# A change to a kernel

A Trainium2 kernel in Tile. Each change is traced through the code before it is run; then its result is given, and at the end why.

## The kernel

This version passes the check below. Parts that the changes do not touch are left out, as marked.

~~~python
from contextlib import ExitStack
import concourse.bass as bass
import concourse.tile as tile
from concourse import mybir
from concourse.masks import make_identity
from concourse._compat import with_exitstack
F32 = mybir.dt.float32
F32R = mybir.dt.float32r
AF = mybir.ActivationFunctionType
ALU = mybir.AluOpType
AX = mybir.AxisListType
PSUM = bass.MemoryType.PSUM
DRAM = bass.MemoryType.DRAM
N = 512
D = 256
NW = 4
EPS = 1e-5
HID = 682
@with_exitstack
def tile_decoder(
    ctx: ExitStack,
    tc: tile.TileContext,
# ... lines 23 to 28 left out
):
    nc = tc.nc
    B = x.shape[0]
    const = ctx.enter_context(tc.tile_pool(name="const", bufs=1))
    ident = const.tile([128, 128], F32, name="ident")
    make_identity(nc, ident)
    nhalf = const.tile([128, 16], F32, name="nhalf")
    nc.vector.memset(nhalf, -0.5)
    drp = ctx.enter_context(tc.tile_pool(name="drp", bufs=2, space=DRAM))
    dr1 = ctx.enter_context(tc.tile_pool(name="dr1", bufs=1, space=DRAM))
    NL = f_w1.shape[0]
    xd = [[dr1.tile([N, D], F32, name=f"xd{s}_{b}") for b in range(B)] for s in range(2 * NL + 2)]
    def tok(a):
        return a.rearrange("(w p) d -> p w d", p=128)
    def mm(out_, a, b_, start, stop):
        nc.tensor.matmul(out_, a, b_, start=start, stop=stop)
    def mm3(out_, terms):
        n = len(terms)
        for i, (a, b_) in enumerate(terms):
            mm(out_, a, b_, i == 0, i == n - 1)
    def passes(ah, al, bh, bl):
        return [(ah, bh), (ah, bl), (al, bh)]
    def load_split(wp, stg, name, src, cols):
        h = wp.tile([128, 2, cols], F32R, name=name + "h", tag=name + "h")
        l = wp.tile([128, 2, cols], F32R, name=name + "l", tag=name + "l")
        v = src.rearrange("(c p) m -> p c m", p=128)
        for c in range(2):
            f = stg.tile([128, cols], F32, name="wst", tag="wst")
            nc.sync.dma_start(out=f, in_=v[:, c])
            nc.scalar.copy(h[:, c], f)
            nc.vector.tensor_tensor(l[:, c], f, h[:, c].bitcast(F32), ALU.subtract)
        return h, l
    def transpose_split(psp, tag, src, hi, lo):
        ps = psp.tile([128, 512], F32, name="trp", tag=tag)
        for w in range(NW):
            nc.tensor.transpose(ps[:, w * 128:(w + 1) * 128], src[:, w, :], ident)
        nc.scalar.copy(hi, ps)
        nc.vector.tensor_tensor(lo, ps, hi.bitcast(F32), ALU.subtract)
    def layer_norm(sp, y, o):
        st = sp.tile([128, NW, 6], F32, name="lnst", tag="lnst")
        mv = sp.tile([128, NW, 2], F32, name="lnmv", tag="lnmv")
        for w in range(NW):
            nc.vector.bn_stats(st[:, w], y[:, w])
            nc.vector.bn_aggr(mv[:, w], st[:, w])
        rstd_scale(sp, mv, y, o)
    def rstd_of(sp, mv):
        rs = sp.tile([128, NW], F32, name="lnrs", tag="lnrs")
        nc.gpsimd.tensor_scalar(rs, mv[:, :, 1], EPS, None, ALU.add)
        nc.gpsimd.tensor_tensor(rs, rs, nhalf[:, :NW], ALU.pow)
        return rs
    def rstd_scale(sp, mv, y, o):
        rs = rstd_of(sp, mv)
        for w in range(NW):
            nc.vector.tensor_scalar(
                o[:, w], y[:, w], mv[:, w, 0:1], rs[:, w:w + 1], ALU.subtract, ALU.mult
            )
    def attentions():
        with ExitStack() as es:
            wp = es.enter_context(tc.tile_pool(name="aw", bufs=1))
            stk = es.enter_context(tc.tile_pool(name="stk", bufs=1))
            stg = es.enter_context(tc.tile_pool(name="awst", bufs=1))
            p2 = es.enter_context(tc.tile_pool(name="ap2", bufs=2))
            p1 = es.enter_context(tc.tile_pool(name="ap1", bufs=1))
            ptp = es.enter_context(tc.tile_pool(name="ptp", bufs=8))
            sp = es.enter_context(tc.tile_pool(name="asm", bufs=3))
            ps_s = es.enter_context(tc.tile_pool(name="ps_s", bufs=2, space=PSUM))
            ps_t = es.enter_context(tc.tile_pool(name="ps_t", bufs=3, space=PSUM))
            ps_o = es.enter_context(tc.tile_pool(name="ps_o", bufs=1, space=PSUM))
            ps_m = es.enter_context(tc.tile_pool(name="ps_m", bufs=2, space=PSUM))
            cs = wp.tile([128, 2, N], F32, name="cs")
            nc.sync.dma_start(out=cs, in_=t_cs.rearrange("t p n -> p t n"))
            NST = 3
            ones = wp.tile([2, N], F32, name="ones")
            nc.vector.memset(ones, 1.0)
            Qst, Kst = [], []
            for i in range(NST):
                q = stk.tile([128, 4, N], F32R, name=f"Qst{i}")
                k = stk.tile([128, 4, N], F32R, name=f"Kst{i}")
# ... lines 107 to 116 left out
            for i in range(2):
                v = stk.tile([128, NW, 16, 32], F32, name=f"Vst{i}")
                nc.gpsimd.memset(v, 1.0)
                Vst.append(v)
            state = {"nst": 0, "nv": 0}
            def load_weights(kind):
                W = {}
                if kind == 0:
                    W["qk"] = load_split(wp, stg, "wqk", s_wqk, 512)
                    W["v"] = load_split(wp, stg, "wv", s_wv, 256)
                    W["p"] = load_split(wp, stg, "wp", s_wp, 256)
                else:
                    h = wp.tile([128, 2, 512], F32R, name="wqkh", tag="wqkh")
                    l = wp.tile([128, 2, 512], F32R, name="wqkl", tag="wqkl")
                    for j, src in enumerate((c_wq, c_wk)):
                        v = src.rearrange("(c p) m -> p c m", p=128)
                        f = stg.tile([128, 2, 256], F32, name="wst2", tag="wst")
                        nc.sync.dma_start(out=f, in_=v)
                        hh = h[:, :, j * 256:(j + 1) * 256]
                        nc.scalar.copy(hh, f)
                        nc.vector.tensor_tensor(
                            l[:, :, j * 256:(j + 1) * 256], f, hh.bitcast(F32), ALU.subtract
                        )
                    W["qk"] = (h, l)
                    W["v"] = load_split(wp, stg, "wv", c_wv, 256)
                    W["p"] = load_split(wp, stg, "wp", c_wo, 256)
                    bqk = wp.tile([128, 4], F32, name="bqk")
                    nc.sync.dma_start(out=bqk, in_=c_bqk)
                    W["bqk"] = bqk
                    bv = wp.tile([128, D], F32, name="bv")
                    nc.sync.dma_start(out=bv, in_=c_bv.to_broadcast([128, D]))
                    W["bv"] = bv
                    bo = wp.tile([128, D], F32, name="bo")
                    nc.sync.dma_start(out=bo, in_=c_bo.to_broadcast([128, D]))
                    W["bo"] = bo
                return W
            def from_dram_T(src, name):
                f = p1.tile([128, 2, N], F32, name="xTf", tag="xTf")
                nc.sync.dma_start(out=f, in_=src.rearrange("(c p) n -> p c n", p=128))
                h = p1.tile([128, 2, N], F32R, name=name + "h", tag=name + "h")
                l = p1.tile([128, 2, N], F32R, name=name + "l", tag=name + "l")
                nc.scalar.copy(h, f)
                nc.gpsimd.tensor_tensor(l, f, h.bitcast(F32), ALU.subtract)
                return h, l
            def proj_stage(kind, b, W):
                S = {}
                if kind == 0:
                    xh, xl = from_dram_T(xT[b], "xq")
                    kh, kl = xh, xl
                    xr = p2.tile([128, NW, D], F32, name="xr", tag="xr")
                    nc.sync.dma_start(out=xr, in_=tok(x[b]))
                    S["res"] = xr
                else:
                    kh, kl = from_dram_T(ctxT[b], "xk")
                    xh = p1.tile([128, 2, N], F32R, name="xqh", tag="xqh")
                    xl = p1.tile([128, 2, N], F32R, name="xql", tag="xql")
                    xr = p2.tile([128, NW, D], F32, name="xr", tag="xr")
                    nc.sync.dma_start(out=xr, in_=tok(xd[0][b]))
                    for c in range(2):
                        transpose_split(
                            ps_m, "m", xr[:, :, c * 128:(c + 1) * 128], xh[:, c], xl[:, c]
                        )
                    nc.gpsimd.tensor_tensor(
                        xr, xr, W["bo"].unsqueeze(1).to_broadcast([128, NW, D]), ALU.add
                    )
                    S["res"] = xr
                wh, wl = W["qk"]
                dh = []
                for j in range(2):
                    sh, sl = (xh, xl) if j == 0 else (kh, kl)
                    hi = p2.tile([128, 2, N], F32R, name="phi", tag="phi")
                    lo = p2.tile([128, 2, N], F32R, name="plo", tag="plo")
                    if kind == 0:
                        A = p1.tile([128, 2, N], F32, name="A", tag="A")
                        T2 = p1.tile([128, 2, N], F32, name="T2", tag="T2")
                    for e in range(2):
                        ps = ps_m.tile([128, N], F32, name="pqk", tag="m")
# ... lines 194 to 200 left out
                        else:
                            bb = W["bqk"][:, j * 2 + e:j * 2 + e + 1]
                            nc.scalar.activation(hi[:, e], ps, AF.Identity, bias=bb)
                            nc.vector.scalar_tensor_tensor(
                                lo[:, e], ps, bb, hi[:, e].bitcast(F32), ALU.add, ALU.subtract
                            )
                    if kind == 0:
# ... lines 208 to 215 left out
                        nc.scalar.copy(hi, A)
                        nc.vector.tensor_tensor(lo, A, hi.bitcast(F32), ALU.subtract)
                    d = drp.tile([16, 2, 8, 2, N], F32, name=f"dh{j}", tag=f"dh{j}")
# ... lines 219 to 223 left out
                    dh.append(d)
                S["stk"] = []
                S["dh"] = dh
                V = Vst[state["nv"] % 2]
                state["nv"] += 1
                vh, vl = W["v"]
                for w in range(NW):
                    ps = ps_m.tile([128, D], F32, name="pv", tag="m")
# ... lines 232 to 244 left out
                S["V"] = V
                S["OT"] = [None, None]
                return S
            def fill_stage(S, half):
                dh = S["dh"]
                if True:
                    i = state["nst"] % NST
                    state["nst"] += 1
                    Q, K = Qst[i], Kst[i]
                    for j, T in enumerate((Q, K)):
                        v = dh[j].rearrange(
                            "(hf g two) r i e n -> hf two (r i e) g n", hf=2, two=2
                        )[half]
                        for par in range(2):
                            r0 = par * 64
                            both, one = (r0 + 16, r0) if j == 0 else (r0, r0 + 32)
                            nc.sync.dma_start(
                                out=T[both:both + 32].bitcast(F32), in_=v[par, 0:32]
                            )
                            nc.sync.dma_start(
                                out=T[one:one + 16].bitcast(F32), in_=v[par, 0:16]
                            )
                    S["stk"].append((Q, K))
            def max_stage(S, half):
                Q, K = S["stk"][half]
                nm = sp.tile([128, NW, 8], F32, name="nm", tag="nm")
                for h8 in range(8):
                    g, par = divmod(h8, 2)
                    r = slice(par * 64, par * 64 + 62)
                    for qc in range(NW):
                        ps = ps_s.tile([128, N], F32, name="pss", tag="s")
                        mm(ps, Q[r, g, qc * 128:qc * 128 + 128], K[r, g, :], True, True)
                        nc.vector.tensor_reduce(
                            nm[:, qc, h8:h8 + 1], ps, AX.X, ALU.max, negate=True
                        )
                pm = ps_m.tile([8, N], F32, name="pm", tag="m")
                for qc in range(NW):
                    nc.tensor.transpose(pm[:, qc * 128:qc * 128 + 128], nm[:, qc, :], ident)
                mh = sp.tile([8, N], F32R, name="mh", tag="mh")
                ml = sp.tile([8, N], F32R, name="ml", tag="ml")
                nc.scalar.copy(mh, pm)
                nc.vector.tensor_tensor(ml, pm, mh.bitcast(F32), ALU.subtract)
                md = drp.tile([2, 8, N], F32, name="md", tag="md")
                nc.sync.dma_start(out=md[0], in_=mh.bitcast(F32))
                nc.sync.dma_start(out=md[1], in_=ml.bitcast(F32))
                for par in range(2):
                    nc.sync.dma_start(
                        out=Q[par * 64 + 62:par * 64 + 64].bitcast(F32),
                        in_=md.rearrange("r (g two) n -> two r g n", two=2)[par],
                    )
            def pv_stage(S, half, scale):
                Q, K = S["stk"][half]
                V = S["V"]
                od = drp.tile([2, 128, N], F32, name="od", tag="od")
                for gi in range(2):
                    po = ps_o.tile([128, N], F32, name="po", tag="o")
                    for kc in range(NW):
                        pts = []
                        for hh in range(4):
                            g, par = gi * 2 + hh // 2, hh % 2
                            r = slice(par * 64, par * 64 + 64)
                            ps = ps_t.tile([128, N], F32, name="pst", tag="t")
                            mm(ps, K[r, g, kc * 128:kc * 128 + 128], Q[r, g, :], True, True)
                            pt = ptp.tile([128, N], F32, name="pt", tag="pt")
                            nc.scalar.activation(pt, ps, AF.Exp, scale=scale)
                            pts.append(pt)
                        for hh in range(4):
                            head = half * 8 + gi * 4 + hh
                            mm(
                                po[hh * 32:hh * 32 + 32, :], V[:, kc, head, :], pts[hh],
                                kc == 0, kc == NW - 1,
                            )
                    ob = p2.tile([128, N], F32, name="ob", tag="ob")
                    nc.scalar.copy(ob, po)
                    nc.sync.dma_start(out=od[gi], in_=ob)
                odv = od.rearrange("g (h r) n -> (g h) r n", r=32)
                sm = sp.tile([128, 32], F32, name="sm", tag="sm")
                nc.sync.dma_start(
                    out=sm, in_=odv[:, 16].rearrange("h (j n) -> h j n", n=32)
                )
                OTr = p2.tile([128, N], F32, name="OTr", tag="OTr")
                nc.sync.dma_start(out=OTr, in_=odv[:, 0:16])
                rs = sp.tile([128, 32], F32, name="rs", tag="rs")
                nc.vector.reciprocal(rs, sm)
                rd = drp.tile([8, N], F32, name="rd", tag="rd")
                nc.sync.dma_start(out=rd.rearrange("h (j n) -> (h j) n", n=32), in_=rs)
                R = p2.tile([128, N], F32, name="R", tag="R")
                nc.sync.dma_start(
                    out=R, in_=rd.unsqueeze(1).to_broadcast([8, 16, N])
                )
                nc.gpsimd.tensor_tensor(OTr, OTr, R, ALU.mult)
                OTh = p2.tile([128, N], F32R, name="OTh", tag=f"OTh{half}")
                OTl = p2.tile([128, N], F32R, name="OTl", tag=f"OTl{half}")
                nc.scalar.copy(OTh, OTr)
                nc.vector.tensor_tensor(OTl, OTr, OTh.bitcast(F32), ALU.subtract)
                S["OT"][half] = (OTh, OTl)
            def end_stage(S, b, W):
                wh, wl = W["p"]
                y = S["res"]
                for w in range(NW):
                    ps = ps_m.tile([128, D], F32, name="pp", tag="m")
                    ts = slice(w * 128, w * 128 + 128)
                    t = []
                    for half in range(2):
                        oh, ol = S["OT"][half]
                        t += passes(oh[:, ts], ol[:, ts], wh[:, half], wl[:, half])
                    mm3(ps, t)
                    nc.vector.tensor_tensor(y[:, w], ps, S["res"][:, w], ALU.add)
                layer_norm(sp, y, y)
                nc.sync.dma_start(out=tok(xd[kind][b]), in_=y)
# ... lines 355 to 358 left out
            Ws = {0: load_weights(0)}
            St = {}
            def begin(i):
                kind, b = seq[i]
                if kind not in Ws:
                    Ws[kind] = load_weights(kind)
                St[i] = proj_stage(kind, b, Ws[kind])
            begin(0)
            fill_stage(St[0], 0)
            max_stage(St[0], 0)
            fill_stage(St[0], 1)
            max_stage(St[0], 1)
            for i in range(len(seq)):
                kind, b = seq[i]
                sc = 0.25 if kind == 0 else 1.0
                nxt = i + 1 < len(seq)
                late = nxt and seq[i + 1] == (1, 0) and B == 1
                if nxt and not late:
                    begin(i + 1)
                    fill_stage(St[i + 1], 0)
                pv_stage(St[i], 0, sc)
                if nxt and not late:
                    max_stage(St[i + 1], 0)
                    fill_stage(St[i + 1], 1)
                pv_stage(St[i], 1, sc)
                end_stage(St[i], b, Ws[kind])
                if late:
                    begin(i + 1)
                    fill_stage(St[i + 1], 0)
                    max_stage(St[i + 1], 0)
                    fill_stage(St[i + 1], 1)
                if nxt:
                    max_stage(St[i + 1], 1)
                del St[i]
    attentions()
    def local_attention(l):
        with ExitStack() as es:
            wp = es.enter_context(tc.tile_pool(name="lw", bufs=1))
            stg = es.enter_context(tc.tile_pool(name="lwst", bufs=2))
            p2 = es.enter_context(tc.tile_pool(name="lp2", bufs=2))
            p3 = es.enter_context(tc.tile_pool(name="lp3", bufs=3))
            sp = es.enter_context(tc.tile_pool(name="lsm", bufs=4))
            ps_m = es.enter_context(tc.tile_pool(name="lps_m", bufs=3, space=PSUM))
            ps_s = es.enter_context(tc.tile_pool(name="lps_s", bufs=2, space=PSUM))
            ps_t = es.enter_context(tc.tile_pool(name="lps_t", bufs=2, space=PSUM))
            ps_o = es.enter_context(tc.tile_pool(name="lps_o", bufs=1, space=PSUM))
            wqh, wql = load_split(wp, stg, "fwqkv", f_wqkv[l], 1536)
            woh = wp.tile([128, 4, D], F32R, name="fwoh")
            wol = wp.tile([128, 4, D], F32R, name="fwol")
            f = stg.tile([128, 4, D], F32, name="wst3", tag="wst")
# ... lines 409 to 411 left out
            mask = wp.tile([128, 2, 256], F32, name="mask")
            nc.sync.dma_start(out=mask, in_=t_mask.rearrange("t p n -> p t n"))
            xp = wp.tile([128, 4, NW, 64], F32, name="xp")
            nc.sync.dma_start(out=xp, in_=t_xp.rearrange("t (w p) d -> p t w d", p=128))
            qk = wp.tile([128, 4, 64], F32, name="qk")
# ... lines 417 to 428 left out
            for b in range(B):
                xs = p2.tile([128, NW, D], F32, name="xs", tag="xs")
                nc.sync.dma_start(out=xs, in_=tok(xd[1 + 2 * l][b]))
                x0h = p2.tile([128, N], F32R, name="x0h", tag="x0h")
                x0l = p2.tile([128, N], F32R, name="x0l", tag="x0l")
                x1h = p2.tile([128, N + 1], F32R, name="x1h", tag="x1h")
                x1l = p2.tile([128, N + 1], F32R, name="x1l", tag="x1l")
# ... lines 436 to 439 left out
                kTh = p2.tile([128, 4, N], F32R, name="kTh", tag="kTh")
                kTl = p2.tile([128, 4, N], F32R, name="kTl", tag="kTl")
                V = p2.tile([128, NW, N], F32, name="V", tag="V")
                for w in range(NW):
                    ts = slice(w * 128, w * 128 + 128)
                    qTh = p3.tile([128, 4, 128], F32R, name="qTh", tag="qTh")
                    qTl = p3.tile([128, 4, 128], F32R, name="qTl", tag="qTl")
                    for j in range(3):
                        ps = ps_m.tile([128, N], F32, name="pqkv", tag="m")
# ... lines 449 to 455 left out
                        sq = p2.tile([128, N], F32, name="sq", tag="sq")
                        nc.scalar.activation(sq, ps, AF.Square)
                        ss = sp.tile([128, 8], F32, name="ss", tag="ss")
# ... lines 459 to 462 left out
                        rn = sp.tile([128, 8], F32, name="rn", tag="rn")
                        nc.gpsimd.tensor_tensor(rn, ss, nhalf[:, :8], ALU.pow)
                        qn = p2.tile([128, 8, 64], F32, name="qn", tag="qn")
# ... lines 466 to 469 left out
                        T2 = p2.tile([128, 8, 64], F32, name="rT2", tag="rT2")
# ... lines 471 to 479 left out
                        T1 = p2.tile([128, 8, 64], F32, name="rT1", tag="rT1")
# ... lines 481 to 484 left out
                        pt = ps_t.tile([128, 4, 128], F32, name="ptr", tag="t")
# ... lines 486 to 496 left out
                    P = p2.tile([128, 8, 256], F32, name="P", tag="P")
                    sm = sp.tile([128, 8], F32, name="lsum", tag="lsum")
                    for h0 in (0, 1, 4, 5):
                        r = slice(h0 % 2 * 64, h0 % 2 * 64 + 64)
                        heads = (h0, h0 + 2)
                        ps = ps_s.tile([128, 2, 256], F32, name="pls", tag="s")
# ... lines 503 to 506 left out
                        ms = p3.tile([128, 2, 256], F32, name="ms", tag="ms")
                        n8 = sp.tile([128, 2], F32, name="n8", tag="n8")
# ... lines 509 to 520 left out
                    rs = sp.tile([128, 8], F32, name="lrs", tag="lrs")
# ... lines 522 to 527 left out
                    PT = p2.tile([128, 8, 2, 128], F32, name="PT", tag="PT")
                    for g in range(4):
                        pt = ps_t.tile([128, 2, 2, 128], F32, name="ptp", tag="t")
# ... lines 531 to 537 left out
                    po = ps_o.tile([128, 4, 128], F32, name="plo", tag="o")
# ... lines 539 to 547 left out
                    OTh = p2.tile([128, 4, 128], F32R, name="LOTh", tag="LOTh")
                    OTl = p2.tile([128, 4, 128], F32R, name="LOTl", tag="LOTl")
                    nc.scalar.copy(OTh, po)
                    nc.vector.tensor_tensor(OTl, po, OTh.bitcast(F32), ALU.subtract)
                    py = ps_m.tile([128, D], F32, name="py", tag="m")
# ... lines 553 to 558 left out
    def feed_forward(l):
        last = l == f_w1.shape[0] - 1
        with ExitStack() as es:
            wp = es.enter_context(tc.tile_pool(name="mw", bufs=1))
            stg = es.enter_context(tc.tile_pool(name="mwst", bufs=1))
            p2 = es.enter_context(tc.tile_pool(name="mp2", bufs=2))
            up = es.enter_context(tc.tile_pool(name="mup", bufs=2))
            sp = es.enter_context(tc.tile_pool(name="msm", bufs=4))
            ps_m = es.enter_context(tc.tile_pool(name="mps_m", bufs=2, space=PSUM))
            ps_g = es.enter_context(tc.tile_pool(name="mps_g", bufs=4, space=PSUM))
            ps_o = es.enter_context(tc.tile_pool(name="mps_o", bufs=2, space=PSUM))
            NC1 = 11 * 128
            w1h = wp.tile([128, 2, NC1], F32R, name="w1h")
            w1l = wp.tile([128, 2, NC1], F32R, name="w1l")
            w1f = stg.tile([128, 2, NC1], F32, name="w1f")
            gb = wp.tile([128, 2, 2], F32, name="gb")
            nc.sync.dma_start(out=gb[:, 0], in_=f_g[l].rearrange("(c p) -> p c", p=128))
            nc.sync.dma_start(out=gb[:, 1], in_=f_b[l].rearrange("(c p) -> p c", p=128))
            b1 = wp.tile([128, 11], F32, name="b1")
# ... lines 578 to 588 left out
            b2 = wp.tile([128, D], F32, name="b2")
# ... lines 590 to 597 left out
            pb = ps_m.tile([128, 11], F32, name="pb", tag="m")
# ... lines 599 to 604 left out
            b1e = wp.tile([128, 11], F32, name="b1e")
# ... lines 606 to 610 left out
            w2h = wp.tile([128, 6, D], F32R, name="w2h")
            w2l = wp.tile([128, 6, D], F32R, name="w2l")
            w2f = stg.tile([128, 6, D], F32, name="w2f")
# ... lines 614 to 622 left out
            for b in range(B):
                hs = p2.tile([128, NW, 128], F32, name="hs", tag="hs")
                nc.vector.memset(hs[0:1, 0], 0.0)
                src = xd[2 + 2 * l][b]
                xs = p2.tile([128, NW, D], F32, name="xs", tag="xs")
# ... lines 628 to 633 left out
                hn = p2.tile([128, 2, NW, 128], F32, name="hn", tag="hn")
                st = sp.tile([128, NW, 2, 6], F32, name="hst", tag="hst")
                mv = sp.tile([128, NW, 2], F32, name="hmv", tag="hmv")
# ... lines 637 to 647 left out
                hTh = p2.tile([128, 2, N], F32R, name="hTh", tag="hTh")
                hTl = p2.tile([128, 2, N], F32R, name="hTl", tag="hTl")
                for c in range(2):
                    transpose_split(ps_m, "m", hn[:, c], hTh[:, c], hTl[:, c])
                xb = p2.tile([128, NW, D], F32, name="xb", tag="xb")
# ... lines 653 to 655 left out
                U = []
                def w1_terms(j, m):
                    t = []
                    for c in range(2):
                        s = slice(j * 128, j * 128 + m)
                        t += passes(w1h[:, c, s], w1l[:, c, s], hTh[:, c], hTl[:, c])
                    return t
                for c in range(6):
                    rows = 128 if c < 5 else 42
                    if c < 5:
                        pa = ps_g.tile([128, N], F32, name="pa", tag="g")
                        mm3(pa, w1_terms(c, 128))
                        pg = ps_g.tile([128, N], F32, name="pg", tag="g")
                        mm3(pg, w1_terms(5 + c, 128))
                        gin, gbias, abias = pg, b1e[:, 5 + c:6 + c], b1e[:, c:c + 1]
                    else:
                        pa = ps_g.tile([128, N], F32, name="pat", tag="g")
# ... lines 673 to 675 left out
                    gg = p2.tile([128, N], F32, name="gg", tag="gg")
# ... lines 677 to 680 left out
                    uh = up.tile([128, N], F32R, name="uh", tag=f"uh{c}")
                    ul = up.tile([128, N], F32R, name="ul", tag=f"ul{c}")
# ... lines 683 to 687 left out
                if last:
                    x0 = p2.tile([128, NW, D], F32, name="x0", tag="x0")
                    nc.sync.dma_start(out=x0, in_=tok(xd[1][b]))
                    nc.gpsimd.tensor_tensor(xb, xb, x0, ALU.add)
                for w in range(NW):
                    ts = slice(w * 128, w * 128 + 128)
                    po = ps_o.tile([128, D], F32, name="po2", tag="o")
# ... lines 695 to 707 left out
def layout(inputs):
# ... lines 709 to 735 left out
    fr = np.tile(fr, (16, 1)).astype(np.float64)
    a["t_cs"] = np.stack([np.cos(fr), np.sin(fr)]).astype(np.float32)
    half = np.arange(0, 64, 2, dtype=np.float32)
# ... lines 739 to 741 left out
    sc = base[None, :] ** ((t - N // 2) / 64.0)[:, None].astype(np.float64)
# ... lines 743 to 753 left out
_ARGS = ["x", "xT", "ctxT", "s_wqk", "s_wv", "s_wp", "c_wq", "c_wk", "c_wv", "c_wo", "c_bqk",
         "c_bv", "c_bo", "f_wqkv", "f_qs", "f_ks", "f_wo", "f_g", "f_b", "f_w1", "f_b1", "f_w2",
         "f_b2", "t_cs", "t_xp", "t_mask"]
def kernel(**inputs):
# ... lines 758 to 762 left out
    for n in _ARGS:
        a = arrays[n]
        args.append(nc.dram_tensor(n, a.shape, mybir.dt.from_np(a.dtype), kind="ExternalInput").ap())
    o = nc.dram_tensor("out", arrays["x"].shape, F32, kind="ExternalOutput").ap()
# ... lines 767 to 771 left out
~~~

## The check

Each version is built for the chip and then run in the instruction-level simulator with its race detector on. The run must end, and the outputs must be finite and agree with the reference within bounds. A version can fail by a data race, a semaphore race, a deadlock, NaN or inf, wrong values, a read of memory that it has not written, or a refusal by the build. The simulator fills memory that was never written with NaN and refuses most reads of bytes that still belong to an earlier tile. Tile gives a tile its slot at its first write; tiles of one tag take their slots in the order in which the code first writes them, while other ready work may be reordered; a deadlock over slots is found when the kernel is built. The race detector takes semaphore waits and drains, with what follows from them, as order. Queue order serves between TensorE's matmuls and transposes, except in the row-tile case below; on another engine it does not order a compute instruction's write after an earlier compute instruction's read, whatever the distance. It also counts as data races, when nothing orders them, two engines on one PSUM bank and 32-partition quadrant, reads included; two matmuls from different row tiles of one tiling mode into one bank and quadrant; and two Pool instructions in which different Q7 cores both read or both write the same 16 partitions, the cores being counted from each operand's start partition. A wait on an engine's compute instruction covers its earlier compute instructions. Most reads of SBUF or PSUM bytes last written under another tensor's name are refused, padding included.

## Change 1, to the kernel above

~~~diff
--- before.py
+++ after.py
@@ -77,11 +77,23 @@
         nc.gpsimd.tensor_tensor(rs, rs, nhalf[:, :NW], ALU.pow)
         return rs
     def rstd_scale(sp, mv, y, o):
-        rs = rstd_of(sp, mv)
+        rstd_apply(rstd_of(sp, mv), mv, y, o)
+    def rstd_apply(rs, mv, y, o):
         for w in range(NW):
             nc.vector.tensor_scalar(
                 o[:, w], y[:, w], mv[:, w, 0:1], rs[:, w:w + 1], ALU.subtract, ALU.mult
             )
+    def merge(jobs):
+        items = []
+        for k, (g, n, t0, t1) in enumerate(jobs):
+            for j in range(n):
+                items.append((t0 + (t1 - t0) * (j + 0.5) / n, k, j))
+        items.sort()
+        for _, k, _ in items:
+            next(jobs[k][0], None)
+        for g, *_ in jobs:
+            for _ in g:
+                pass
     def attentions():
         with ExitStack() as es:
             wp = es.enter_context(tc.tile_pool(name="aw", bufs=1))
@@ -90,6 +102,7 @@
             p2 = es.enter_context(tc.tile_pool(name="ap2", bufs=2))
             p1 = es.enter_context(tc.tile_pool(name="ap1", bufs=1))
             ptp = es.enter_context(tc.tile_pool(name="ptp", bufs=8))
+            p3 = es.enter_context(tc.tile_pool(name="ap3", bufs=3))
             sp = es.enter_context(tc.tile_pool(name="asm", bufs=3))
             ps_s = es.enter_context(tc.tile_pool(name="ps_s", bufs=2, space=PSUM))
             ps_t = es.enter_context(tc.tile_pool(name="ps_t", bufs=3, space=PSUM))
@@ -118,7 +131,6 @@
                 v = stk.tile([128, NW, 16, 32], F32, name=f"Vst{i}")
                 nc.gpsimd.memset(v, 1.0)
                 Vst.append(v)
-            state = {"nst": 0, "nv": 0}
             def load_weights(kind):
                 W = {}
                 if kind == 0:
@@ -126,8 +138,8 @@
                     W["v"] = load_split(wp, stg, "wv", s_wv, 256)
                     W["p"] = load_split(wp, stg, "wp", s_wp, 256)
                 else:
-                    h = wp.tile([128, 2, 512], F32R, name="wqkh", tag="wqkh")
-                    l = wp.tile([128, 2, 512], F32R, name="wqkl", tag="wqkl")
+                    h = wp.tile([128, 2, 512], F32R, name="wqkh1", tag="wqkh1")
+                    l = wp.tile([128, 2, 512], F32R, name="wqkl1", tag="wqkl1")
                     for j, src in enumerate((c_wq, c_wk)):
                         v = src.rearrange("(c p) m -> p c m", p=128)
                         f = stg.tile([128, 2, 256], F32, name="wst2", tag="wst")
@@ -138,8 +150,8 @@
                             l[:, :, j * 256:(j + 1) * 256], f, hh.bitcast(F32), ALU.subtract
                         )
                     W["qk"] = (h, l)
-                    W["v"] = load_split(wp, stg, "wv", c_wv, 256)
-                    W["p"] = load_split(wp, stg, "wp", c_wo, 256)
+                    W["v"] = load_split(wp, stg, "wv1", c_wv, 256)
+                    W["p"] = load_split(wp, stg, "wp1", c_wo, 256)
                     bqk = wp.tile([128, 4], F32, name="bqk")
                     nc.sync.dma_start(out=bqk, in_=c_bqk)
                     W["bqk"] = bqk
@@ -158,36 +170,46 @@
                 nc.scalar.copy(h, f)
                 nc.gpsimd.tensor_tensor(l, f, h.bitcast(F32), ALU.subtract)
                 return h, l
-            def proj_stage(kind, b, W):
-                S = {}
+            def load_stage(i):
+                kind, b = seq[i]
+                S = St[i] = {"kind": kind, "b": b, "stk": [], "OT": [None, None]}
+                if kind not in Ws:
+                    Ws[kind] = load_weights(kind)
+                S["W"] = Ws[kind]
+                xr = p3.tile([128, NW, D], F32, name="xr", tag="xr")
+                S["res"] = xr
                 if kind == 0:
-                    xh, xl = from_dram_T(xT[b], "xq")
-                    kh, kl = xh, xl
-                    xr = p2.tile([128, NW, D], F32, name="xr", tag="xr")
+                    S["q"] = S["k"] = from_dram_T(xT[b], "xq")
                     nc.sync.dma_start(out=xr, in_=tok(x[b]))
-                    S["res"] = xr
                 else:
-                    kh, kl = from_dram_T(ctxT[b], "xk")
-                    xh = p1.tile([128, 2, N], F32R, name="xqh", tag="xqh")
-                    xl = p1.tile([128, 2, N], F32R, name="xql", tag="xql")
-                    xr = p2.tile([128, NW, D], F32, name="xr", tag="xr")
+                    S["k"] = from_dram_T(ctxT[b], "xk")
                     nc.sync.dma_start(out=xr, in_=tok(xd[0][b]))
-                    for c in range(2):
-                        transpose_split(
-                            ps_m, "m", xr[:, :, c * 128:(c + 1) * 128], xh[:, c], xl[:, c]
-                        )
-                    nc.gpsimd.tensor_tensor(
-                        xr, xr, W["bo"].unsqueeze(1).to_broadcast([128, NW, D]), ALU.add
-                    )
-                    S["res"] = xr
+                yield
+            def proj_stage(i):
+                S = St[i]
+                kind, b, W = S["kind"], S["b"], S["W"]
+                kh, kl = S["k"]
                 wh, wl = W["qk"]
-                dh = []
-                for j in range(2):
-                    sh, sl = (xh, xl) if j == 0 else (kh, kl)
+                S["dh"] = [None, None]
+                for j in (1, 0):
+                    if j == 0 and kind == 1:
+                        xh = p1.tile([128, 2, N], F32R, name="xqh", tag="xqh")
+                        xl = p1.tile([128, 2, N], F32R, name="xql", tag="xql")
+                        xr = S["res"]
+                        for c in range(2):
+                            transpose_split(
+                                ps_m, "m", xr[:, :, c * 128:(c + 1) * 128], xh[:, c], xl[:, c]
+                            )
+                            yield
+                        nc.gpsimd.tensor_tensor(
+                            xr, xr, W["bo"].unsqueeze(1).to_broadcast([128, NW, D]), ALU.add
+                        )
+                        S["q"] = (xh, xl)
+                    sh, sl = S["k"] if j else S["q"]
                     hi = p2.tile([128, 2, N], F32R, name="phi", tag="phi")
                     lo = p2.tile([128, 2, N], F32R, name="plo", tag="plo")
+                    A = p1.tile([128, 2, N], F32, name="A", tag="A")
                     if kind == 0:
-                        A = p1.tile([128, 2, N], F32, name="A", tag="A")
                         T2 = p1.tile([128, 2, N], F32, name="T2", tag="T2")
                     for e in range(2):
                         ps = ps_m.tile([128, N], F32, name="pqk", tag="m")
@@ -200,10 +222,8 @@
                             nc.scalar.copy(A[:, e], ps)
                         else:
                             bb = W["bqk"][:, j * 2 + e:j * 2 + e + 1]
-                            nc.scalar.activation(hi[:, e], ps, AF.Identity, bias=bb)
-                            nc.vector.scalar_tensor_tensor(
-                                lo[:, e], ps, bb, hi[:, e].bitcast(F32), ALU.add, ALU.subtract
-                            )
+                            nc.scalar.activation(A[:, e], ps, AF.Identity, bias=bb)
+                        yield
                     if kind == 0:
                         nc.gpsimd.tensor_tensor(
                             T2, A, cs[:, 1:2].to_broadcast([128, 2, N]), ALU.mult
@@ -213,19 +233,18 @@
                         )
                         nc.gpsimd.tensor_tensor(A[:, 0], A[:, 0], T2[:, 1], ALU.subtract)
                         nc.gpsimd.tensor_tensor(A[:, 1], A[:, 1], T2[:, 0], ALU.add)
-                        nc.scalar.copy(hi, A)
-                        nc.vector.tensor_tensor(lo, A, hi.bitcast(F32), ALU.subtract)
+                        yield
+                    nc.scalar.copy(hi, A)
+                    nc.gpsimd.tensor_tensor(lo, A, hi.bitcast(F32), ALU.subtract)
                     d = drp.tile([16, 2, 8, 2, N], F32, name=f"dh{j}", tag=f"dh{j}")
                     for r, s in enumerate((hi, lo)):
                         nc.sync.dma_start(
                             out=d[:, r].rearrange("h i e n -> h i (e n)"),
                             in_=s.bitcast(F32).rearrange("p e n -> p (e n)"),
                         )
-                    dh.append(d)
-                S["stk"] = []
-                S["dh"] = dh
-                V = Vst[state["nv"] % 2]
-                state["nv"] += 1
+                    S["dh"][j] = d
+                    yield
+                V = S["V"] = Vst[i % 2]
                 vh, vl = W["v"]
                 for w in range(NW):
                     ps = ps_m.tile([128, D], F32, name="pv", tag="m")
@@ -242,105 +261,141 @@
                             V[:, w, :, 0:16], pv,
                             W["bv"].rearrange("p (h d) -> p h d", d=16), ALU.add,
                         )
-                S["V"] = V
-                S["OT"] = [None, None]
-                return S
-            def fill_stage(S, half):
+                    yield
+            def fill_stage(i, half):
+                S = St[i]
                 dh = S["dh"]
-                if True:
-                    i = state["nst"] % NST
-                    state["nst"] += 1
-                    Q, K = Qst[i], Kst[i]
-                    for j, T in enumerate((Q, K)):
-                        v = dh[j].rearrange(
-                            "(hf g two) r i e n -> hf two (r i e) g n", hf=2, two=2
-                        )[half]
-                        for par in range(2):
-                            r0 = par * 64
-                            both, one = (r0 + 16, r0) if j == 0 else (r0, r0 + 32)
-                            nc.sync.dma_start(
-                                out=T[both:both + 32].bitcast(F32), in_=v[par, 0:32]
+                k = (2 * i + half) % NST
+                for j, T in ((1, Kst[k]), (0, Qst[k])):
+                    v = dh[j].rearrange(
+                        "(hf g two) r i e n -> hf two (r i e) g n", hf=2, two=2
+                    )[half]
+                    for par in range(2):
+                        r0 = par * 64
+                        both, one = (r0 + 16, r0) if j == 0 else (r0, r0 + 32)
+                        nc.sync.dma_start(
+                            out=T[both:both + 32].bitcast(F32), in_=v[par, 0:32]
+                        )
+                        nc.sync.dma_start(
+                            out=T[one:one + 16].bitcast(F32), in_=v[par, 0:16]
+                        )
+                S["stk"].append((Qst[k], Kst[k]))
+                yield
+            def max_stage(i, half):
+                Q, K = St[i]["stk"][half]
+                for gi in range(2):
+                    nm = sp.tile([128, 4, NW], F32, name="nm", tag="nm")
+                    for hh in range(4):
+                        g, par = gi * 2 + hh // 2, hh % 2
+                        r = slice(par * 64, par * 64 + 62)
+                        for qc in range(NW):
+                            ps = ps_s.tile([128, N], F32, name="pss", tag="s")
+                            mm(ps, Q[r, g, qc * 128:qc * 128 + 128], K[r, g, :], True, True)
+                            nc.vector.tensor_reduce(
+                                nm[:, hh, qc:qc + 1], ps, AX.X, ALU.max, negate=True
                             )
-                            nc.sync.dma_start(
-                                out=T[one:one + 16].bitcast(F32), in_=v[par, 0:16]
-                            )
-                    S["stk"].append((Q, K))
-            def max_stage(S, half):
-                Q, K = S["stk"][half]
-                nm = sp.tile([128, NW, 8], F32, name="nm", tag="nm")
-                for h8 in range(8):
-                    g, par = divmod(h8, 2)
-                    r = slice(par * 64, par * 64 + 62)
-                    for qc in range(NW):
-                        ps = ps_s.tile([128, N], F32, name="pss", tag="s")
-                        mm(ps, Q[r, g, qc * 128:qc * 128 + 128], K[r, g, :], True, True)
-                        nc.vector.tensor_reduce(
-                            nm[:, qc, h8:h8 + 1], ps, AX.X, ALU.max, negate=True
-                        )
-                pm = ps_m.tile([8, N], F32, name="pm", tag="m")
-                for qc in range(NW):
-                    nc.tensor.transpose(pm[:, qc * 128:qc * 128 + 128], nm[:, qc, :], ident)
-                mh = sp.tile([8, N], F32R, name="mh", tag="mh")
-                ml = sp.tile([8, N], F32R, name="ml", tag="ml")
-                nc.scalar.copy(mh, pm)
-                nc.vector.tensor_tensor(ml, pm, mh.bitcast(F32), ALU.subtract)
-                md = drp.tile([2, 8, N], F32, name="md", tag="md")
-                nc.sync.dma_start(out=md[0], in_=mh.bitcast(F32))
-                nc.sync.dma_start(out=md[1], in_=ml.bitcast(F32))
-                for par in range(2):
+                            yield
+                    pm = ps_m.tile([16, 128], F32, name="pm", tag="m")
+                    nc.tensor.transpose(pm, nm.rearrange("p h c -> p (h c)"), ident)
+                    mhl = sp.tile([16, 2, 128], F32R, name="mhl", tag="mhl")
+                    nc.scalar.copy(mhl[:, 0], pm)
+                    nc.vector.tensor_tensor(
+                        mhl[:, 1], pm, mhl[:, 0].bitcast(F32), ALU.subtract
+                    )
+                    md = drp.tile([2, 2, 2, N], F32, name="md", tag="md")
                     nc.sync.dma_start(
-                        out=Q[par * 64 + 62:par * 64 + 64].bitcast(F32),
-                        in_=md.rearrange("r (g two) n -> two r g n", two=2)[par],
+                        out=md.rearrange("r g two (c n) -> (g two c) r n", c=NW),
+                        in_=mhl.bitcast(F32),
                     )
-            def pv_stage(S, half, scale):
-                Q, K = S["stk"][half]
-                V = S["V"]
-                od = drp.tile([2, 128, N], F32, name="od", tag="od")
-                for gi in range(2):
-                    po = ps_o.tile([128, N], F32, name="po", tag="o")
-                    for kc in range(NW):
-                        pts = []
-                        for hh in range(4):
-                            g, par = gi * 2 + hh // 2, hh % 2
-                            r = slice(par * 64, par * 64 + 64)
-                            ps = ps_t.tile([128, N], F32, name="pst", tag="t")
-                            mm(ps, K[r, g, kc * 128:kc * 128 + 128], Q[r, g, :], True, True)
-                            pt = ptp.tile([128, N], F32, name="pt", tag="pt")
-                            nc.scalar.activation(pt, ps, AF.Exp, scale=scale)
-                            pts.append(pt)
-                        for hh in range(4):
-                            head = half * 8 + gi * 4 + hh
-                            mm(
-                                po[hh * 32:hh * 32 + 32, :], V[:, kc, head, :], pts[hh],
-                                kc == 0, kc == NW - 1,
-                            )
+                    for par in range(2):
+                        nc.sync.dma_start(
+                            out=Q[par * 64 + 62:par * 64 + 64, 2 * gi:2 * gi + 2].bitcast(F32),
+                            in_=md[:, :, par],
+                        )
+                    yield
+            def pv_all():
+                pend = []
+                for i in range(len(seq)):
+                    scale = 0.25 if seq[i][0] == 0 else 1.0
+                    for half in range(2):
+                        S = St[i]
+                        Q, K = S["stk"][half]
+                        V = S["V"]
+                        S["od", half] = drp.tile([2, 128, N], F32, name="od", tag="od")
+                        for gi in range(2):
+                            S["po", half, gi] = ps_o.tile([128, N], F32, name="po", tag="o")
+                            for kc in range(NW):
+                                pts = []
+                                for hh in range(4):
+                                    g, par = gi * 2 + hh // 2, hh % 2
+                                    r = slice(par * 64, par * 64 + 64)
+                                    ps = ps_t.tile([128, N], F32, name="pst", tag="t")
+                                    mm(ps, K[r, g, kc * 128:kc * 128 + 128], Q[r, g, :], True, True)
+                                    pt = ptp.tile([128, N], F32, name="pt", tag="pt")
+                                    nc.scalar.activation(pt, ps, AF.Exp, scale=scale)
+                                    pts.append(pt)
+                                    if hh < 3:
+                                        yield
+                                if pend:
+                                    pend.pop()()
+                                pend.append(
+                                    lambda S=S, V=V, half=half, gi=gi, kc=kc, pts=pts: pv_mm(
+                                        S, V, half, gi, kc, pts
+                                    )
+                                )
+                                yield
+                pend.pop()()
+                yield
+            def pv_mm(S, V, half, gi, kc, pts):
+                po = S["po", half, gi]
+                for hh in (3, 0, 1, 2):
+                    head = half * 8 + gi * 4 + hh
+                    mm(
+                        po[hh * 32:hh * 32 + 32, :], V[:, kc, head, :], pts[hh],
+                        kc == 0, kc == NW - 1,
+                    )
+                if kc == NW - 1:
                     ob = p2.tile([128, N], F32, name="ob", tag="ob")
                     nc.scalar.copy(ob, po)
+                    od = S["od", half]
                     nc.sync.dma_start(out=od[gi], in_=ob)
-                odv = od.rearrange("g (h r) n -> (g h) r n", r=32)
-                sm = sp.tile([128, 32], F32, name="sm", tag="sm")
-                nc.sync.dma_start(
-                    out=sm, in_=odv[:, 16].rearrange("h (j n) -> h j n", n=32)
-                )
-                OTr = p2.tile([128, N], F32, name="OTr", tag="OTr")
-                nc.sync.dma_start(out=OTr, in_=odv[:, 0:16])
+                    if gi == 1:
+                        odv = od.rearrange("g (h r) n -> (g h) r n", r=32)
+                        sm = sp.tile([128, 32], F32, name="sm", tag="sm")
+                        nc.sync.dma_start(
+                            out=sm, in_=odv[:, 16].rearrange("h (j n) -> h j n", n=32)
+                        )
+                        OTr = p2.tile([128, N], F32, name="OTr", tag="OTr")
+                        nc.sync.dma_start(out=OTr, in_=odv[:, 0:16])
+                        S["nrm", half] = (sm, OTr)
+            def norm_a(i, half):
+                S = St[i]
+                sm, OTr = S["nrm", half]
                 rs = sp.tile([128, 32], F32, name="rs", tag="rs")
                 nc.vector.reciprocal(rs, sm)
                 rd = drp.tile([8, N], F32, name="rd", tag="rd")
                 nc.sync.dma_start(out=rd.rearrange("h (j n) -> (h j) n", n=32), in_=rs)
                 R = p2.tile([128, N], F32, name="R", tag="R")
-                nc.sync.dma_start(
-                    out=R, in_=rd.unsqueeze(1).to_broadcast([8, 16, N])
-                )
+                nc.sync.dma_start(out=R, in_=rd.unsqueeze(1).to_broadcast([8, 16, N]))
+                S["R", half] = R
+                yield
+            def norm_b(i, half):
+                S = St[i]
+                sm, OTr = S["nrm", half]
+                R = S["R", half]
                 nc.gpsimd.tensor_tensor(OTr, OTr, R, ALU.mult)
                 OTh = p2.tile([128, N], F32R, name="OTh", tag=f"OTh{half}")
                 OTl = p2.tile([128, N], F32R, name="OTl", tag=f"OTl{half}")
                 nc.scalar.copy(OTh, OTr)
-                nc.vector.tensor_tensor(OTl, OTr, OTh.bitcast(F32), ALU.subtract)
+                nc.gpsimd.tensor_tensor(OTl, OTr, OTh.bitcast(F32), ALU.subtract)
                 S["OT"][half] = (OTh, OTl)
-            def end_stage(S, b, W):
-                wh, wl = W["p"]
+                yield
+            def end_stage(i):
+                S = St[i]
+                wh, wl = S["W"]["p"]
                 y = S["res"]
+                st = sp.tile([128, NW, 6], F32, name="lnst", tag="lnst")
+                mv = sp.tile([128, NW, 2], F32, name="lnmv", tag="lnmv")
                 for w in range(NW):
                     ps = ps_m.tile([128, D], F32, name="pp", tag="m")
                     ts = slice(w * 128, w * 128 + 128)
@@ -349,47 +404,52 @@
                         oh, ol = S["OT"][half]
                         t += passes(oh[:, ts], ol[:, ts], wh[:, half], wl[:, half])
                     mm3(ps, t)
-                    nc.vector.tensor_tensor(y[:, w], ps, S["res"][:, w], ALU.add)
-                layer_norm(sp, y, y)
-                nc.sync.dma_start(out=tok(xd[kind][b]), in_=y)
+                    nc.vector.tensor_tensor(y[:, w], ps, y[:, w], ALU.add)
+                    nc.vector.bn_stats(st[:, w], y[:, w])
+                    nc.vector.bn_aggr(mv[:, w], st[:, w])
+                    yield
+                rs = rstd_of(sp, mv)
+                yield
+                rstd_apply(rs, mv, y, y)
+                nc.sync.dma_start(out=tok(xd[S["kind"]][S["b"]]), in_=y)
+                del St[i]
+                yield
             seq = []
             for kind in range(2):
                 for b in range(B):
                     seq.append((kind, b))
-            Ws = {0: load_weights(0)}
+            Ws = {}
             St = {}
-            def begin(i):
-                kind, b = seq[i]
-                if kind not in Ws:
-                    Ws[kind] = load_weights(kind)
-                St[i] = proj_stage(kind, b, Ws[kind])
-            begin(0)
-            fill_stage(St[0], 0)
-            max_stage(St[0], 0)
-            fill_stage(St[0], 1)
-            max_stage(St[0], 1)
-            for i in range(len(seq)):
-                kind, b = seq[i]
-                sc = 0.25 if kind == 0 else 1.0
-                nxt = i + 1 < len(seq)
-                late = nxt and seq[i + 1] == (1, 0) and B == 1
-                if nxt and not late:
-                    begin(i + 1)
-                    fill_stage(St[i + 1], 0)
-                pv_stage(St[i], 0, sc)
-                if nxt and not late:
-                    max_stage(St[i + 1], 0)
-                    fill_stage(St[i + 1], 1)
-                pv_stage(St[i], 1, sc)
-                end_stage(St[i], b, Ws[kind])
-                if late:
-                    begin(i + 1)
-                    fill_stage(St[i + 1], 0)
-                    max_stage(St[i + 1], 0)
-                    fill_stage(St[i + 1], 1)
-                if nxt:
-                    max_stage(St[i + 1], 1)
-                del St[i]
+            L = len(seq)
+            pv = pv_all()
+            def take(g, n):
+                for _ in range(n):
+                    next(g)
+                    yield
+            NP = {0: 10 + 2, 1: 10 + 2}
+            merge([(load_stage(0), 1, 0, 0), (proj_stage(0), 12, 0.1, 0.4)])
+            merge([(fill_stage(0, 0), 1, 0, 0), (max_stage(0, 0), 34, 0, 1)]
+                  + ([(load_stage(1), 1, 0.5, 0.5)] if L > 1 else []))
+            merge([(fill_stage(0, 1), 1, 0, 0)])
+            for i in range(L):
+                nxt = i + 1 < L
+                merge(
+                    [(take(pv, 32), 32, 0, 1), (max_stage(i, 1), 34, 0, 1)]
+                    + ([(norm_a(i - 1, 1), 1, 0.25, 0.25), (norm_b(i - 1, 1), 1, 0.5, 0.5),
+                        (end_stage(i - 1), 6, 0.6, 1)] if i else [])
+                    + ([(proj_stage(i + 1), 12, 0, 0.6), (fill_stage(i + 1, 0), 1, 0.7, 0.7)]
+                       if nxt else [])
+                )
+                merge(
+                    [(take(pv, 32), 32, 0, 1),
+                     (norm_a(i, 0), 1, 0.25, 0.25), (norm_b(i, 0), 1, 0.5, 0.5)]
+                    + ([(fill_stage(i + 1, 1), 1, 0.1, 0.1), (max_stage(i + 1, 0), 34, 0, 1)]
+                       if nxt else [])
+                    + ([(load_stage(i + 2), 1, 0.2, 0.2)] if i + 2 < L else [])
+                )
+            merge([(pv, 1, 0, 0)])
+            merge([(norm_a(L - 1, 1), 1, 0, 0), (norm_b(L - 1, 1), 1, 0.1, 0.1),
+                   (end_stage(L - 1), 6, 0.2, 1)])
     attentions()
     def local_attention(l):
         with ExitStack() as es:
~~~

### Trace

1. Hunks in order.
- H1: `rstd_apply` is split out, and `merge` interleaves generators by time key.
- H2: new SBUF pool `ap3`, bufs=3.
- H3: `state` is removed.
- H4: cross weights get their own tags `wqkh1`, `wqkl1`, `wv1h/l`, `wp1h/l` in `aw`.
- H5: `load_stage`; `xr` moves to `ap3`; `proj_stage` runs j in (1,0).
- H6: kind 1 writes `A`, and `lo` moves to GpSimd.
- H7: `Vst[i % 2]`, stack index `(2*i+half) % 3`; `max_stage` per gi with new `nm`, `pm`, `mhl`, `md`.
- H8: `pv_all` defers `pv_mm` by one group; `norm_a`, `norm_b`; `end_stage` is inlined.
- H9: new schedule.

2. Left out: the `Qst`/`Kst` initialisation, the matmul lines of `proj_stage`, and `kernel` (so B is unknown).

3. SBUF sum, bytes per partition, change 1.
- const: 512 + 64 = 576.
- `aw`: cs 4096; ones 2048; kind 0 weights 2×4096 + 4×2048 = 16384; kind 1 weights 16384 (new); bqk 32 padded; bv and bo 2048. Total 40992.
- `stk`: 6×8192 + 2×8192 = 65536. `awst`: 2048.
- `ap2`, per slot: phi and plo 8192; ob, OTr, R 6144; four OT tags 8192. That is 22528, ×2 = 45056.
- `ap1`: xTf, xqh, xql, xkh, xkl, A, T2 = 7×4096 = 28672.
- `ptp` 16384. `ap3` 12288.
- `asm`, per slot: nm 64, mhl 1024, sm 128, rs 128, lnst 96, lnmv 32, lnrs 32 = 1504, ×3 = 4512.
- Total 216064.

The Trainium skill, "SBUF — State Buffer", gives 224 KiB less a 16 KiB scratch, about 208 KiB = 212992. The sum is 3072 above that.

4. The same sum for the passing version tests the limit. `aw` 24608; `ap2` with xr 53248; no `ap3`; `asm` (nm 128, mh and ml 4096, 416 other) ×3 = 13920. Total: 576 + 24608 + 65536 + 2048 + 53248 + 28672 + 16384 + 13920 = 204992, which fits under 212992. The net growth is 16384 + 4096 − 9408 = 11072, and 204992 + 11072 = 216064 agrees with step 3. Each tag reserves bufs slots and all these pools are open in one `ExitStack`, so the new total does not fit. `ones` is `[2, N]` but costs its 2048 bytes on all partitions. Even without it the total is 214016, still over. Finding: no space at build.

5. PSUM: 2+3+1+2 = 8 banks, unchanged. `pm` is `[16,128]`, one bank in tag m. The transpose input `[128,16]` gives `[16,128]`, which matches.

6. Do the generator counts hold? `pv_all` yields 4 per kc, so 32 per half. `take(pv,32)` twice per i ends at the last yield, and `merge([(pv,1,0,0)])` runs the final `pend.pop()()`. `max_stage` yields 2×17 = 34. `proj_stage` yields 2×4+4 = 12 for kind 0 and 2×3+2+4 = 12 for kind 1. `end_stage` yields 6. All agree with the constants.

7. Are the dictionary keys ready? `S["nrm", 0]` is set by the deferred `pv_mm` at the 4th step of the second merge, time 3.5/32 = 0.11, before `norm_a` at 0.25. The same holds for half 1 in the next first merge. `del St[i-1]` happens near 0.97, after its last use. `S["stk"][0]` of i+1 is appended at 0.7 of the first merge, and `S["stk"][1]` at 0.1 of the second. No lookup fails.

8. Stack rotation. For i=0: half 0 uses k=0, half 1 uses k=1.
- `fill_stage(1,0)` writes k=2, which is free.
- `fill_stage(1,1)` writes k=0 in the second merge, after all score matmuls of (0,0) were traced in the first.
- `fill_stage(2,0)` writes k=1 in the first merge of i=1, after (0,1) has finished.
- `max_stage(i,1)` is drained before pv reads that stack, and `max_stage(i+1,0)` likewise, so rows 62:64 are written first.

No stack is overwritten early.

9. Is `Vst[(i+1)%2]` overwritten while the deferred `pv_mm` of (i−1, half 1, gi 1, kc 3) still needs it? That call is traced at 0.11 of the first merge of i. The V writes are steps 8 to 11 of `proj_stage(i+1)`, from 0.6×8.5/12 = 0.425 on. The read comes first in program order.

10. Slots.
- `pt`: four tiles are pending while four new ones are written, then the pop releases the old four; 8 slots are exactly enough.
- `po` (bufs=1): the group for kc=3 and its copy to `ob` are traced before the next `po` is first written.
- `xr`: tile i+2 is written in the second merge of i, after `end_stage(i-1)`. Live tiles are i, i+1, i+2, so three slots.
- `xqh`/`xql`: `load_stage(i+2)` follows `proj_stage(i+1)`, the last reader.
- `OTh0`: i−1 is read by `end_stage(i-1)` before `norm_b(i,0)`.

No cycle appears.

11. The DRAM read `xd[0][b]` in `load_stage(i+2)`, with seq index B+b, is traced in the second merge of i = B+b−2. Its writer `end_stage(b)` is traced in the first merge of b+1. The order holds when B+b−2 ≥ b+1, so B ≥ 3. For B ≤ 2 the read would precede the write, giving unwritten memory. This depends on B and would come at run time, after the build.

12. Accumulation in `po`: hh order (3,0,1,2) writes four separate 32-partition quadrants, each with start at kc == 0. The Trainium skill, "PSUM — Partial Sum Buffer", states that groups in different quadrants of one bank are independent. The order is harmless.

13. New GpSimd operations. `lo = A − hi` and `OTl = OTr − OTh` take SBUF operands only, all starting at partition 0, so no PSUM operand appears. Their outputs are F32R tiles, as in the unchanged `from_dram_T` line; the Trainium skill does not say more on that dtype for GpSimd. For kind 1, `A[:, e]` is written for both e before `nc.scalar.copy(hi, A)`.

14. Layout of maxima. `mhl` partition = hh×4 + c, with hh = 2·g + par. The `md` view `(g two c) r n` matches that, and its strides 1024, 512, 128 merge. `md[:, :, par]` is `[r, g, N]`, matching `Q[62:64, 2gi:2gi+2]`.

15. Weighing. The SBUF total of 216064 bytes exceeds about 212992 on every schedule and is met at build time, ahead of the B-dependent read in step 11. The margin is 3 KiB against an approximate limit, which leaves some doubt. The forecast is a refusal by the build for lack of SBUF space.

Verdict before the run: the build refuses it (chance of passing: 12 in 100).

### Result

The version was refused by the build.

~~~text
ValueError: Not enough space for pool "asm" with 4.40625 kb per partition, max_allocated=0 in MemoryType.SB. There was 1.25 kb per partition left
  Pool allocated at kernel.py:106
  line 828, in kernel: tile_decoder(tc, *args, o)
~~~

## Trying a fix

Steps 3 and 4 found it. The message's 4.40625 kb is step 3's 4512 bytes for `asm`; 1.25 kb is 1280. At least 3232 bytes must go. Each `OTh{half}`/`OTl{half}` tile is read by its `end_stage` before the successor's `norm_b`, so one slot suffices.

~~~diff
--- before.py
+++ after.py
@@ -385,6 +385,6 @@
                 R = S["R", half]
                 nc.gpsimd.tensor_tensor(OTr, OTr, R, ALU.mult)
-                OTh = p2.tile([128, N], F32R, name="OTh", tag=f"OTh{half}")
-                OTl = p2.tile([128, N], F32R, name="OTl", tag=f"OTl{half}")
+                OTh = p1.tile([128, N], F32R, name="OTh", tag=f"OTh{half}")
+                OTl = p1.tile([128, N], F32R, name="OTl", tag=f"OTl{half}")
                 nc.scalar.copy(OTh, OTr)
                 nc.gpsimd.tensor_tensor(OTl, OTr, OTh.bitcast(F32), ALU.subtract)
~~~

Four tags of 2048 bytes each lose one slot, 8192 bytes in all, so 9472 are left for `asm`, which needs 4512. Each `merge` drains its jobs, so the earlier `end_stage` is traced before its tile's slot is written again, and no slot cycle should arise. The remaining risk is step 11: with B of 1 or 2, `load_stage` reads `xd[0][b]` before it is written. B is not printed. Chance of passing: 72 in 100.

The patched version passed the check.

The pass confirms that freeing 8192 bytes is enough for `asm`, and that one slot per tag brings no slot deadlock or race in the simulator; the patched version was not run on a chip. The patch cures the fault for the check. It gives up the second slot of the `OTh`/`OTl` tags, so `norm_b` can no longer write these tiles ahead of the previous `end_stage`'s reads. The `load_stage` read of `xd[0][b]` for a B of 1 or 2 stays unmended.

## Why change 1 failed

The rule comes from the build's refusal: all SBUF pools open at once in `attentions` must fit together, each tag reserving bufs slots. In the first kernel both kinds of weights shared one set of tags, and `xr` had two slots, so the two-slot `OTh`/`OTl` tags in `ap2` still fitted. The trace's estimate of the space was close but not exact: nothing printed explains the other 160 bytes of the shortfall.

On a chip. The build refuses this version, so no program exists and nothing reaches a chip.

The trace in hindsight. Steps 3 and 4 decided it, and their sums recount correctly. The doubt of step 15 about the approximate limit is settled: the version fell 3232 bytes short, 160 more than the 3072 of step 3. Step 3 rested on the left-out `Qst`/`Kst` initialisation and the left-out lines of `proj_stage` adding no tile, and step 9 on the left-out V writes. Step 1 is wrong that `end_stage` is inlined: `def end_stage(i):` stays, and it is its `layer_norm` call that is inlined. The `xd[0][b]` read of step 11 stands unchanged in the patched version, which passed, so B is likely 3 or more; the value of B is not printed.

To carry over. When a change adds or enlarges tiles, or gives them their own tags or more slots, add up tag size × bufs in bytes for every SBUF pool open at once, and test the sum against about 208 KiB and against the same sum for the version that built.
